# A change to a kernel

A Trainium2 kernel in Tile for eight cores. Each change is traced through the code before it is run; then its result is given, and at the end why.

## The inputs

From the reference program:

~~~python
kernel_name = 'mk_adj_preln_d1_adj_r2_1dba7e'
_drawn_inputs = setup_float32
def setup_float32(seed: int=0):
    np.random.seed(seed)
    _w = jnp.asarray
    def _rec_inputs():
        import jax
        import jax.numpy as jnp
        _gk = jax.random.key(0)
        x = -0.0002928 + 1 * jax.random.normal(jax.random.fold_in(_gk, 1), (4096, 256), jnp.float32)
        _a = jax.random.bernoulli(jax.random.fold_in(_gk, 2), 0.000488281, (4096, 4096))
        _a = jnp.logical_or(_a, jnp.swapaxes(_a, -1, -2))
        _a = jnp.logical_or(_a, jnp.eye(4096, dtype=bool))
        _af = _a.astype(jnp.float32)
        _af = _af * jax.random.uniform(jax.random.fold_in(_gk, 3), (4096, 4096), jnp.float32, 0.05, 1)
        adj = _af
        return (x, adj)
    x, adj = _rec_inputs()
    def _L0_gnn_setup():
        import jax, jax.numpy as jnp
        import numpy as np
        N = 4096
        DIN = 256
        DOUT = 256
        key = jax.random.key(0)
        k1, k2, k3 = jax.random.split(key, 3)
        x = jax.random.normal(k1, (N, DIN), dtype=jnp.float32)
        adj = jax.random.uniform(k2, (N, N), dtype=jnp.float32)
        W = jax.random.normal(k3, (DIN, DOUT), dtype=jnp.float32) * (1.0 / np.sqrt(DIN))
        b = jnp.zeros((DOUT,), dtype=jnp.float32)
        return {'x': x, 'adj': adj, 'W': W, 'b': b}
    _L0_gnn_all = _L0_gnn_setup()
    _L0_gnn_in = {k: v for k, v in _L0_gnn_all.items() if k in ('W', 'b')}
    del _L0_gnn_all
    return {'x': x, 'adj': adj, 'L0_gnn_W': _L0_gnn_in['W'], 'L0_gnn_b': _L0_gnn_in['b']}
def setup_float32(seed=0):
    import zlib
    import numpy as np
    out = dict(_drawn_inputs(seed))
    spreads = {'L0_gnn_b': (0.0, 0.1)}
    factors = {}
    for name, (base, spread) in spreads.items():
        noise = np.random.default_rng([zlib.crc32(name.encode()), seed]).standard_normal(out[name].shape)
        drawn = base * np.exp(spread * noise) if base else spread * noise
        out[name] = jnp.asarray(drawn.astype(out[name].dtype))
    for name, factor in factors.items():
        out[name] = (out[name] * factor).astype(out[name].dtype)
    return out
def setup_inputs():
    return {k: jnp.asarray(v).astype(jnp.bfloat16) for k, v in setup_float32(0).items()}
~~~

## The kernel

This version passes the check below.

~~~python
import numpy as np
import concourse.bass as bass
import concourse.tile as tile
from concourse import mybir
from concourse.libnrt import (
    PhysicalAddress,
    get_dma_mask_from_physical,
    logical_to_physical_core_id,
)
N, D, P = 4096, 256, 128
BF = mybir.dt.bfloat16
F32 = mybir.dt.float32
AF = mybir.ActivationFunctionType
OP = mybir.AluOpType
ET = mybir.EngineType
TINY = 1.3e-35
QMIN = 3.7e-18
def input_shard_spec():
    return {"adj": (("core_b", "hbm", "core_a"), None)}
def kernel(tc, ins, outs):
    nc = tc.nc
    x, adj, W, b = ins["x"], ins["adj"], ins["L0_gnn_W"], ins["L0_gnn_b"]
    out = outs[0]
    cst = np.zeros((P, 292), np.float32)
    cst[:, :128] = np.eye(P)
    cst[:, 128:160] = np.tile(np.eye(32), (4, 1))
    cst[:, 160:164] = np.repeat(np.eye(4), 32, axis=0)
    cst[:4, 164:292] = np.repeat(np.eye(4), 32, axis=1)
    const_d = nc.inline_tensor(cst.astype(mybir.dt.np(BF)), name="const_tab")
    with (
        tc.sbuf_pool(name="const", bufs=1) as cp,
        tc.sbuf_pool(name="big", bufs=1) as bp,
        tc.sbuf_pool(name="work", bufs=2) as wp,
        tc.psum_pool(name="acc", bufs=1) as ap_,
        tc.psum_pool(name="ps", bufs=1) as pp,
        tc.psum_pool(name="small", bufs=1) as sp_,
    ):
        a_nat = [bp.tile([P, 4, 1024], BF, name=f"a_nat{s}") for s in range(4)]
        a_t = [bp.tile([P, 16, P, 2], BF, name=f"a_t{s}") for s in range(4)]
        x_own = bp.tile([P, 4, D], BF, name="x_own")
        x_res = bp.tile([P, 4, D], BF, name="x_res")
        hr = bp.tile([P, 4, D], BF, name="hr")
        ht = bp.tile([P, 8, P], BF, name="ht")
        p_own = [bp.tile([P, D], BF, name=f"p_own{s}") for s in range(4)]
        p_all = [bp.tile([P, 8, D], BF, name=f"p_all{s}") for s in range(4)]
        pg = [bp.tile([P, 8, D], BF, name=f"pg{s}") for s in range(4)]
        rs_all = [bp.tile([4, 8, 32], F32, name=f"rs_all{s}") for s in range(4)]
        gath = [bp.tile([P, 8, D], BF, name=f"gath{s}") for s in range(4)]
        o_sb = [bp.tile([P, D], BF, name=f"o_sb{s}") for s in range(4)]
        parts = [cp.tile([P, 4], F32, name=f"part{s}") for s in range(4)]
        part_b = cp.tile([P, 4], F32, name="part_b")
        d_all = [cp.tile([P, 8], F32, name=f"d_all{s}") for s in range(4)]
        d_own = cp.tile([P, 4], F32, name="d_own")
        bank = [ap_.tile([P, 512], F32, name=f"acc{s}") for s in range(4)]
        acc = [t[:, :D] for t in bank]
        col_ps = sp_.tile([P, 512], F32, name="col_ps")
        row_bank = sp_.tile([P, 128], F32, name="row_bank")
        row_ps = [row_bank[0:4, 32 * s : 32 * s + 32] for s in range(4)]
        pw3 = sp_.tile([P, 512], F32, name="pw3")
        oc = pw3[:, 256:260]
        cbf = cp.tile([P, 292], BF, name="cbf")
        cf = cp.tile([P, 164], F32, name="cf")
        ident = cbf[:, 0:128]
        fold = cf[:, 0:32]
        blk_t = cf[:, 32:36]
        blk = cf[0:4, 36:164]
        fold4 = cp.tile([P, 4, P], BF, name="fold4")
        rsc = cp.tile([P, 4], F32, name="rsc")
        q_own = [cp.tile([4, 32], F32, name=f"q{s}") for s in range(4)]
        w_sb = cp.tile([P, 2, D], BF, name="w_sb")
        b_bc = cp.tile([P, D], BF, name="b_bc")
        ones_c = cp.tile([4, 1], F32, name="ones_c")
        eps = cp.tile([P, 1], F32, name="eps")
        st = cp.tile([P, 4, 6], F32, name="st")
        mv = cp.tile([P, 4, 2], F32, name="mv")
        std = cp.tile([P, 4], F32, name="std")
        rstd = cp.tile([P, 4], F32, name="rstd")
        steps, by = [], {}
        def step(name, eng, dur, deps, prio, fn, at=0.0, lat=0.0):
            by[name] = dict(name=name, eng=eng, dur=dur, deps=list(deps), prio=prio, fn=fn, at=at, lat=lat)
            steps.append(by[name])
        def order():
            free, left, out_ = {}, list(steps), []
            done = {}
            while left:
                best = None
                for o in left:
                    if any(d not in done for d in o["deps"]):
                        continue
                    r = o["at"]
                    for d in o["deps"]:
                        p = by[d]
                        r = max(r, done[d] + p["lat"] + (0.06 if p["eng"] == o["eng"] else 0.16))
                    t = max(r, free.get(o["eng"], 0.0))
                    k = (t, o["prio"])
                    if best is None or k < best[0]:
                        best = (k, o, t)
                (_, _), o, t = best
                out_.append((t, o))
                left.remove(o)
                done[o["name"]] = t + o["dur"]
                free[o["eng"]] = t + o["dur"]
            out_.sort(key=lambda to: to[0])
            return [o for _, o in out_]
        LOAD_AT = (11.8, 14.0, 14.8, 15.6, 16.4, 17.2, 18.45, 20.65, 21.45, 23.7, 24.5, 25.3, 27.5, 28.3, 29.1, 30.0)
        v, sc_, g, pe = nc.vector, nc.scalar, nc.gpsimd, nc.tensor
        a_rows = adj[:, :].rearrange("(m ii s) (q c) -> s m q ii c", m=4, ii=32, s=4, q=4)
        loads = []
        def sync_dep(inst, on, why):
            tc.add_manual_dep(
                inst.ins, on.ins.name,
                mybir.DependencyInfo(mybir.DependencyClass.Sync, mybir.DependencyReason.DATA),
                reason=why,
            )
        def load(eng, s, m):
            ld = eng.dma_start(out=a_nat[s][:, m, :], in_=a_rows[s, m])
            deep = 3 if 5 < len(loads) < 13 else 4
            if len(loads) >= deep:
                sync_dep(ld, loads[-deep], "keep the DMA queues short for the exchanges")
            loads.append(ld)
        def tr(s, m):
            dst = a_t[s][:, :, :, :].rearrange("p t r e -> p t (r e)").bitcast(F32)
            v.transpose(
                dst[:, :, 32 * m : 32 * m + 32].rearrange("p (r c) i -> p r c i", r=8),
                a_nat[s][:, m, :].bitcast(F32).rearrange("p (r i c) -> p r c i", r=8, i=32, c=2),
            )
        first = [0] * 4
        def unit(s, sc, js):
            c, e = divmod(sc, 2)
            for r in js:
                first[s] += 1
                pe.matmul(
                    acc[s], a_t[s][:, 2 * r + c, :, e], pg[sc][:, r, :],
                    start=(first[s] == 1), stop=(first[s] == 32),
                )
        RS = ("AAAA", "TTAA", "TTAA", "AAAH")
        def rs_pe(s, m):
            ms_ = [i for i in range(4) if RS[s][i] == "T"]
            for k in range(2):
                pe.matmul(
                    bank[3][:], fold4[:, m, :], a_nat[s][:, m, 512 * k : 512 * k + 512],
                    start=(m == ms_[0] and k == 0), stop=(m == ms_[-1] and k == 1),
                )
        def rs_act(s, m, lo, hi):
            junk = wp.tile([P, 1024], BF, name="junk", tag="junk")
            sc_.activation(
                junk[:, : hi - lo], a_nat[s][:, m, lo:hi], AF.Copy, accum_out=parts[s][:, m : m + 1]
            )
        def rs_red(s):
            junk = wp.tile([P, 512], BF, name="junk3", tag="junk3")
            sc_.activation(junk[:], bank[3][:], AF.Copy, accum_out=rsc[:, s : s + 1])
        fcs = [cp.tile([P, 32], F32, name=f"fc{s}") for s in range(4)]
        ms = [cp.tile([4, 32], F32, name=f"m{s}") for s in range(4)]
        rcs = [cp.tile([P, 8], F32, name=f"rc{s}") for s in range(4)]
        rco = cp.tile([P, 4], F32, name="rco")
        mos = [cp.tile([4, 4, 32], F32, name=f"mo{s}") for s in range(4)]
        def row_mm(s):
            ops = [(parts[s][:], fold)]
            if "T" in RS[s]:
                ops.append((blk_t, fcs[s][:]))
            if "H" in RS[s]:
                ops.append((part_b[:], fold))
            for k, (lhs, rhs) in enumerate(ops):
                pe.matmul(row_ps[s], lhs, rhs, start=k == 0, stop=k == len(ops) - 1)
        def send(k, dst, src):
            inc = cc.remote_dma_broadcast_einops(
                dst[:], src, remote_sem=cc.sems[k], repeat="R p f -> S p R f"
            )
            cc.wait_inc(cc.sems[k], inc, acquire=[dst[:]])
        def d_tr(s):
            for hh in range(2):
                vw = rs_all[s][:, 4 * hh : 4 * hh + 4, :].rearrange("p q j -> p (q j)")
                pe.transpose(col_ps[:, 8 * s + 4 * hh : 8 * s + 4 * hh + 4], vw, fold[0:4, 0:4])
        def msk(dst, src, rc):
            v.scalar_tensor_tensor(out=dst, in0=src, scalar=QMIN, in1=rc, op0=OP.is_gt, op1=OP.mult)
        def scale(e, s, r):
            src, dst, sca = p_all[s][:, r, :], pg[s][:, r, :], d_all[s][:, r : r + 1]
            if e == "A":
                sc_.activation(dst, src, AF.Copy, scale=sca)
            elif e == "P":
                g.tensor_scalar(out=dst, in0=src, scalar1=sca, scalar2=1.0, op0=OP.mult, op1=OP.mult)
            else:
                v.tensor_scalar(out=dst, in0=src, scalar1=sca, scalar2=None, op0=OP.mult)
        ht_ps = pp.tile([P, 8, P], BF, name="ht_ps")
        pws = {}
        def ln(s):
            v.tensor_scalar(
                out=hr[:, s, :], in0=x_own[:, s, :], scalar1=mv[:, s, 0:1], scalar2=0.0,
                op0=OP.subtract, op1=OP.max,
            )
        def h_tr(s):
            for c in range(2):
                pe.transpose(ht_ps[:, 2 * s + c, :], hr[:, s, 128 * c : 128 * c + 128], ident)
        def p_mm(s):
            pws[s] = (bank[s] if s < 3 else pw3)[:, :D]
            for c in range(2):
                pe.matmul(pws[s], ht[:, 2 * s + c, :], w_sb[:, c, :], start=(c == 0), stop=(c == 1))
        def fold_build():
            v.tensor_copy(cf[:], cbf[:, 128:292])
            for m in range(4):
                v.tensor_copy(fold4[:, m, 32 * m : 32 * m + 32], cbf[:, 128:160])
        X_AT, MM = 12.7, 0.24
        step("fold4", "D", 0.5, [], 0, fold_build, at=11.8)
        for s in range(4):
            gq = s // 2
            step(f"st{s}", "D", 0.335, ["fold4"], 1, lambda s=s: v.bn_stats(out=st[:, s, :], in_=x_own[:, s, :]), at=X_AT)
            step(f"ag{s}", "D", 0.075, [f"st{s}"], 0.9, lambda s=s: v.bn_aggr(out=mv[:, s, :], in_=st[:, s, :]))
            step(f"hr{s}", "D", 0.2, [f"ag{s}"], 0.8, lambda s=s: ln(s))
            step(f"htr{s}", "T", 0.22, [f"hr{s}"], 1, lambda s=s: h_tr(s))
            step(f"pmm{s}", "T", 2 * MM, [f"ht{gq}"], 1 if s < 2 else 14, lambda s=s: p_mm(s), at=13.6)
            step(
                f"pev{s}", "A", 0.36, [f"pmm{s}", f"rstd{gq}"], 1 if s < 2 else 14,
                lambda s=s: sc_.activation(
                    p_own[s][:], pws[s], AF.Copy, scale=rstd[:, s : s + 1]
                ),
            )
            step(
                f"psend{s}", "P", 0.05, [f"pev{s}"] + ([f"rsend{s - 1}"] if s else []), 1,
                lambda s=s: send(s, p_all[s], p_own[s][:]),
            )
            step(f"pdma{s}", f"P{s}", 0.0, [f"psend{s}"], 5, None, lat=3.2)
        for gq in range(2):
            sl = slice(2 * gq, 2 * gq + 2)
            dp = [f"ag{2 * gq}", f"ag{2 * gq + 1}"]
            step(f"std{gq}", "A", 0.2, dp, 0.5, lambda sl=sl: sc_.activation(std[:, sl], mv[:, sl, 1], AF.Sqrt, bias=eps[:]))
            step(f"rstd{gq}", "D", 0.09, [f"std{gq}"], 0.7, lambda sl=sl: v.reciprocal(rstd[:, sl], std[:, sl]))
            step(
                f"ht{gq}", "D", 0.33, [f"htr{2 * gq}", f"htr{2 * gq + 1}"], 0.6,
                lambda gq=gq: v.tensor_copy(ht[:, 4 * gq : 4 * gq + 4, :], ht_ps[:, 4 * gq : 4 * gq + 4, :]),
            )
        for k in range(26):
            step(
                f"warm{k}", "T", 0.2, ["fold4"], 99,
                lambda: pe.matmul(col_ps[:, 256:512], ident, fold4[:, 0:2, :].rearrange("p m i -> p (m i)"), start=True, stop=True),
                at=12.6 + 0.2 * k,
            )
        for n in range(16):
            s, m = divmod(n, 4)
            step(f"ld{n}", f"L{n}", 0.0, [], 6, None, at=LOAD_AT[n])
            step(f"tr{s}{m}", "D", 0.6, [f"ld{n}"], 20 + s, lambda s=s, m=m: tr(s, m))
            kind = RS[s][m]
            if kind == "T":
                prev = [f"rs{s}{m - 1}"] if m else [f"red{s - 1}"] if s and "T" in RS[s - 1] else []
                step(f"rs{s}{m}", "T", 0.53, [f"ld{n}", "fold4"] + prev, 10 + s, lambda s=s, m=m: rs_pe(s, m))
            elif kind == "A":
                step(f"rs{s}{m}", "A", 1.04, [f"ld{n}"], 10 + s, lambda s=s, m=m: rs_act(s, m, 0, 1024))
            else:
                step(f"rs{s}{m}", "A", 0.62, [f"ld{n}"], 10, lambda s=s, m=m: rs_act(s, m, 0, 512))
                step(
                    f"rs{s}{m}b", "D", 0.6, [f"ld{n}"], 5,
                    lambda s=s, m=m: v.tensor_reduce(
                        out=part_b[:, m : m + 1], in_=a_nat[s][:, m, 512:], op=OP.add, axis=mybir.AxisListType.X
                    ),
                )
        plans = ("DDDPDDDP", "DDDPDDPD", "DDDPDDPD", "DDDADDAP")
        cost = {"D": 0.2, "A": 0.4, "P": 0.45}
        for s in range(4):
            rs = [o for o in (f"rs{s}{m}{b_}" for m in range(4) for b_ in ("", "b")) if o in by and RS[s][int(o[3])] != "T"]
            if "T" in RS[s]:
                step(
                    f"red{s}", "A", 0.58, [f"rs{s}{m}" for m in range(4) if RS[s][m] == "T"], 2,
                    lambda s=s: rs_red(s),
                )
                step(
                    f"fc{s}", "A", 0.2, [f"red{s}"], 2,
                    lambda s=s: sc_.activation(fcs[s][:], fold, AF.Copy, scale=rsc[:, s : s + 1]),
                )
                rs.append(f"fc{s}")
            step(f"row{s}", "T", 0.1, rs, 2, lambda s=s: row_mm(s))
            step(
                f"mx{s}", "D", 0.1, [f"row{s}"], 2,
                lambda s=s: v.tensor_scalar(out=ms[s][:], in0=row_ps[s], scalar1=TINY, scalar2=None, op0=OP.max),
            )
            step(f"q{s}", "A", 0.12, [f"mx{s}"], 2, lambda s=s: sc_.activation(q_own[s][:], ms[s][:], AF.Sqrt))
            step(f"rsend{s}", "P", 0.05, [f"q{s}"], 0, lambda s=s: send(4 + s, rs_all[s], q_own[s][:]))
            step(f"rdma{s}", f"R{s}", 0.0, [f"rsend{s}"], 0, None, lat=1.6 if s < 3 else 0.7)
            step(f"dtr{s}", "T", 0.15, [f"rdma{s}"], 2, lambda s=s: d_tr(s))
            step(f"rc{s}", "D", 0.12, [f"dtr{s}"], 2, lambda s=s: v.reciprocal(rcs[s][:], col_ps[:, 8 * s : 8 * s + 8]))
            step(f"d{s}", "D", 0.08, [f"rc{s}"], 2, lambda s=s: msk(d_all[s][:], col_ps[:, 8 * s : 8 * s + 8], rcs[s][:]))
            for r in range(8):
                e = plans[s][r]
                step(
                    f"sc{s}{r}", e, cost[e], [f"d{s}", f"pdma{s}"], 8 + s + r / 10,
                    lambda e=e, s=s, r=r: scale(e, s, r),
                )
            step(
                f"mo{s}", "P", 0.41, [f"q{s}", f"psend{min(s + 1, 3)}"], 30,
                lambda s=s: g.tensor_tensor(
                    mos[s][:], blk.rearrange("p (m i) -> p m i", m=4),
                    q_own[s][:].unsqueeze(1).broadcast_to([4, 4, 32]), op=OP.mult,
                ),
            )
            step(
                f"oc{s}", "T", 0.1, [f"mo{s}"], 30,
                lambda s=s: pe.matmul(
                    oc[:, s : s + 1], mos[s][:].rearrange("p m i -> p (m i)"), ones_c[:], start=True, stop=True
                ),
            )
            for sc in range(4):
                for hf in range(2):
                    js = range(4 * hf, 4 * hf + 4)
                    dp = [f"tr{s}{m}" for m in range(4)] + [f"sc{sc}{r}" for r in js]
                    if s == 3:
                        dp.append("red2")
                    step(f"u{s}{sc}{hf}", "T", 4 * 0.131, dp, 40 + 4 * s + sc, lambda s=s, sc=sc, js=js: unit(s, sc, js))
        step("rco", "D", 0.09, [f"oc{s}" for s in range(4)], 30, lambda: v.reciprocal(rco[:], oc))
        step("down", "D", 0.08, ["rco"], 30, lambda: msk(d_own[:], oc, rco[:]))
        t1s = [cp.tile([P, D], F32, name=f"t1_{s}") for s in range(4)]
        for s in range(4):
            step(
                f"ep{s}", "D", 0.4, [f"u{s}{sc}{hf}" for sc in range(4) for hf in range(2)] + ["down"], 3,
                lambda s=s: v.scalar_tensor_tensor(
                    out=t1s[s][:], in0=acc[s], scalar=d_own[:, s : s + 1], in1=b_bc[:], op0=OP.mult, op1=OP.add
                ),
            )
            step(
                f"eq{s}", "D", 0.34, [f"ep{s}"], 3,
                lambda s=s: v.scalar_tensor_tensor(
                    out=o_sb[s][:], in0=t1s[s][:], scalar=0.0, in1=x_res[:, s, :], op0=OP.max, op1=OP.add
                ),
            )
        with (
            tc.collective(
                replica_groups=[list(range(8))],
                shared_outs=[*[t[:] for t in p_all], *[t[:] for t in rs_all], *[t[:] for t in gath]],
                sems=12,
            ) as cc,
            tc.manual_schedule(engines={ET.PE, ET.DVE, ET.Activation, ET.SP, ET.Pool}),
        ):
            pid = nc.sync.partition_id()
            load(nc.scalar, 0, 0)
            nc.scalar.dma_start(out=cbf[:], in_=const_d[:, :])
            nc.scalar.preload_act_table(AF.Sqrt)
            nc.gpsimd.dma_start(out=w_sb[:], in_=W[:, :].rearrange("(c p) d -> p c d", p=P))
            xq = x[:, :].rearrange("(q u) d -> q u d", q=4)[:, bass.ds(pid * P, P), :]
            nc.sync.dma_start(
                out=x_own[:].rearrange("p s d -> p (s d)"),
                in_=xq.rearrange("q (i s) d -> q i (s d)", s=4),
            )
            for n in range(1, 16):
                load(nc.sync, *divmod(n, 4))
            xr = nc.sync.dma_start(
                out=x_res[:],
                in_=x[bass.ds((pid & 3) * 1024 + (pid & 4) * 128, 512), :].rearrange("(u s) d -> u s d", s=4),
            )
            sync_dep(xr, loads[-1], "after the shard")
            nc.sync.dma_start(out=b_bc[:], in_=b[:].rearrange("(o d) -> o d", o=1).broadcast_to([P, D]))
            v.memset(fold4[:], 0.0)
            v.memset(ones_c[:], 1.0)
            v.memset(eps[:], 1e-5)
            v.memset(part_b[:], 0.0)
            for s in range(4):
                v.memset(parts[s][:], 0.0)
            for o in order():
                if o["fn"] is not None:
                    o["fn"]()
            ov = out[:, :].rearrange("(r u s) d -> s u r d", r=8, s=4, u=P)
            for arm in tc.SwitchCoreId([ET.Pool, ET.SP]):
                lg = arm.logical
                rank, base = lg % 8, lg - lg % 8
                blk_i = 2 * (rank % 4) + rank // 4
                root = logical_to_physical_core_id(base, arm.node_id_4, trn_type="TRN2")
                mask = get_dma_mask_from_physical(arm.pa.phys, root)
                pa = PhysicalAddress.from_phys(root)
                for s in range(4) if rank else ():
                    cc.remote_dma(
                        gath[s][:, blk_i, :], o_sb[s][:], remote_sem=cc.sems[8 + s],
                        pid=pa.pnc, routing_id=pa.rid, dma_engine_mask=mask,
                    )
                if rank == 0:
                    tot = sum(
                        get_dma_mask_from_physical(
                            logical_to_physical_core_id(base + k, arm.node_id_4, trn_type="TRN2"), root
                        ).bit_count()
                        for k in range(1, 8)
                    )
                    for s in range(4):
                        nc.sync.dma_start(out=ov[s, :, 0, :], in_=o_sb[s][:])
                        cc.wait_inc(cc.sems[8 + s], tot, acquire=[gath[s][:, 1:, :]])
                        nc.sync.dma_start(out=ov[s, :, 1:, :], in_=gath[s][:, 1:, :])
~~~

## The check

Each version is built for the chip and then run in the instruction-level simulator with its race detector on. The run must end, and the outputs must be finite and agree with the reference within bounds. A version can fail by a data race, a semaphore race, a deadlock, NaN or inf, wrong values, a read of memory that it has not written, or a refusal by the build. The simulator fills memory that was never written with NaN and refuses most reads of bytes that still belong to an earlier tile. Tile gives a tile its slot at its first write; tiles of one tag take their slots in the order in which the code first writes them, while other ready work may be reordered; a deadlock over slots is found when the kernel is built.

## Change 1, to the kernel above

~~~diff
--- before.py
+++ after.py
@@ -1,3 +1,4 @@
+import re
 import numpy as np
 import concourse.bass as bass
 import concourse.tile as tile
@@ -79,30 +80,63 @@
         def step(name, eng, dur, deps, prio, fn, at=0.0, lat=0.0):
             by[name] = dict(name=name, eng=eng, dur=dur, deps=list(deps), prio=prio, fn=fn, at=at, lat=lat)
             steps.append(by[name])
+        def urgency(n):
+            if n == "fold4":
+                return 0
+            k = re.match(r"[a-z0]*[a-z]", n).group(0)
+            s = int(n[len(k)]) if n[len(k) :] else 0
+            if k in ("st", "ag", "hr", "htr", "pmm", "pev", "psend", "pdma"):
+                if k in ("psend", "pdma") or (k in ("pmm", "pev") and s == 1):
+                    return (1, 5, 9, 12)[s]
+                return 1 if s < 2 else 5
+            if k in ("std", "rstd", "ht"):
+                return 1 if s == 0 else 5
+            c = (2, 6, 9, 12)
+            if k in ("ld", "rs", "red", "fc", "row", "mx", "q", "rsend", "rdma", "dtr", "rc", "d"):
+                return c[s] if k != "ld" else 0
+            if k == "tr":
+                return c[s] + 1
+            if k == "sc":
+                return c[s] + 2
+            if k in ("mo", "oc", "rco0", "down0"):
+                return 14.5
+            if k == "u":
+                sc = int(n[2])
+                top = max(s, sc)
+                if top < 3:
+                    return c[top] + (2.4 if s == top else 2.5)
+                return 15 + 0.1 * s + (0.3 if s == 3 and sc < 3 else 0.4 if s == 3 else 0)
+            return 16 if k in ("ep", "eq") else 99
         def order():
-            free, left, out_ = {}, list(steps), []
-            done = {}
-            while left:
-                best = None
-                for o in left:
-                    if any(d not in done for d in o["deps"]):
-                        continue
-                    r = o["at"]
-                    for d in o["deps"]:
-                        p = by[d]
-                        r = max(r, done[d] + p["lat"] + (0.06 if p["eng"] == o["eng"] else 0.16))
-                    t = max(r, free.get(o["eng"], 0.0))
-                    k = (t, o["prio"])
-                    if best is None or k < best[0]:
-                        best = (k, o, t)
-                (_, _), o, t = best
-                out_.append((t, o))
-                left.remove(o)
+            busy, done, out_ = {}, {}, []
+            for o in steps:
+                o["prio"] = urgency(o["name"])
+            rank_of = {n: k for k, n in enumerate(by)}
+            todo = sorted(steps, key=lambda o: (o["prio"], rank_of[o["name"]]))
+            def place(o):
+                if o["name"] in done:
+                    return
+                r = o["at"]
+                for d in o["deps"]:
+                    p = by[d]
+                    place(p)
+                    gap = 0.13 if p["eng"] == o["eng"] else 0.2 if p["eng"] == "T" else 0.15
+                    if p["eng"] == o["eng"] and p["eng"] in "TP":
+                        gap = 0.0
+                    r = max(r, done[d] + p["lat"] + gap)
+                t = r
+                for lo, hi in sorted(busy.setdefault(o["eng"], [])):
+                    if t + o["dur"] <= lo:
+                        break
+                    t = max(t, hi)
+                busy[o["eng"]].append((t, t + o["dur"]))
                 done[o["name"]] = t + o["dur"]
-                free[o["eng"]] = t + o["dur"]
-            out_.sort(key=lambda to: to[0])
-            return [o for _, o in out_]
-        LOAD_AT = (11.8, 14.0, 14.8, 15.6, 16.4, 17.2, 18.45, 20.65, 21.45, 23.7, 24.5, 25.3, 27.5, 28.3, 29.1, 30.0)
+                out_.append((t, len(out_), o))
+            for o in todo:
+                place(o)
+            out_.sort(key=lambda to: to[:2])
+            return [o for _, _, o in out_]
+        LOAD_AT = (11.8, 14.0, 14.8, 15.6, 16.4, 17.2, 18.5, 20.7, 21.5, 22.3, 24.4, 25.2, 26.1, 27.8, 29.0, 29.9)
         v, sc_, g, pe = nc.vector, nc.scalar, nc.gpsimd, nc.tensor
         a_rows = adj[:, :].rearrange("(m ii s) (q c) -> s m q ii c", m=4, ii=32, s=4, q=4)
         loads = []
@@ -114,7 +148,7 @@
             )
         def load(eng, s, m):
             ld = eng.dma_start(out=a_nat[s][:, m, :], in_=a_rows[s, m])
-            deep = 3 if 5 < len(loads) < 13 else 4
+            deep = 3 if len(loads) > 5 else 4
             if len(loads) >= deep:
                 sync_dep(ld, loads[-deep], "keep the DMA queues short for the exchanges")
             loads.append(ld)
@@ -125,6 +159,7 @@
                 a_nat[s][:, m, :].bitcast(F32).rearrange("p (r i c) -> p r c i", r=8, i=32, c=2),
             )
         first = [0] * 4
+        q_inst = {}
         def unit(s, sc, js):
             c, e = divmod(sc, 2)
             for r in js:
@@ -152,7 +187,7 @@
         fcs = [cp.tile([P, 32], F32, name=f"fc{s}") for s in range(4)]
         ms = [cp.tile([4, 32], F32, name=f"m{s}") for s in range(4)]
         rcs = [cp.tile([P, 8], F32, name=f"rc{s}") for s in range(4)]
-        rco = cp.tile([P, 4], F32, name="rco")
+        rco = cp.tile([P, 4], F32, name="rco0")
         mos = [cp.tile([4, 4, 32], F32, name=f"mo{s}") for s in range(4)]
         def row_mm(s):
             ops = [(parts[s][:], fold)]
@@ -271,9 +306,9 @@
                 f"mx{s}", "D", 0.1, [f"row{s}"], 2,
                 lambda s=s: v.tensor_scalar(out=ms[s][:], in0=row_ps[s], scalar1=TINY, scalar2=None, op0=OP.max),
             )
-            step(f"q{s}", "A", 0.12, [f"mx{s}"], 2, lambda s=s: sc_.activation(q_own[s][:], ms[s][:], AF.Sqrt))
+            step(f"q{s}", "A", 0.12, [f"mx{s}"], 2, lambda s=s: q_inst.__setitem__(s, sc_.activation(q_own[s][:], ms[s][:], AF.Sqrt)))
             step(f"rsend{s}", "P", 0.05, [f"q{s}"], 0, lambda s=s: send(4 + s, rs_all[s], q_own[s][:]))
-            step(f"rdma{s}", f"R{s}", 0.0, [f"rsend{s}"], 0, None, lat=1.6 if s < 3 else 0.7)
+            step(f"rdma{s}", f"R{s}", 0.0, [f"rsend{s}"], 0, None, lat=1.3 if s < 3 else 0.95)
             step(f"dtr{s}", "T", 0.15, [f"rdma{s}"], 2, lambda s=s: d_tr(s))
             step(f"rc{s}", "D", 0.12, [f"dtr{s}"], 2, lambda s=s: v.reciprocal(rcs[s][:], col_ps[:, 8 * s : 8 * s + 8]))
             step(f"d{s}", "D", 0.08, [f"rc{s}"], 2, lambda s=s: msk(d_all[s][:], col_ps[:, 8 * s : 8 * s + 8], rcs[s][:]))
@@ -291,7 +326,7 @@
                 ),
             )
             step(
-                f"oc{s}", "T", 0.1, [f"mo{s}"], 30,
+                f"oc{s}", "T", 0.1, [f"mo{s}", "pev3"], 30,
                 lambda s=s: pe.matmul(
                     oc[:, s : s + 1], mos[s][:].rearrange("p m i -> p (m i)"), ones_c[:], start=True, stop=True
                 ),
@@ -300,15 +335,14 @@
                 for hf in range(2):
                     js = range(4 * hf, 4 * hf + 4)
                     dp = [f"tr{s}{m}" for m in range(4)] + [f"sc{sc}{r}" for r in js]
-                    if s == 3:
-                        dp.append("red2")
+                    dp.append("red2" if s == 3 else f"pev{s}")
                     step(f"u{s}{sc}{hf}", "T", 4 * 0.131, dp, 40 + 4 * s + sc, lambda s=s, sc=sc, js=js: unit(s, sc, js))
-        step("rco", "D", 0.09, [f"oc{s}" for s in range(4)], 30, lambda: v.reciprocal(rco[:], oc))
-        step("down", "D", 0.08, ["rco"], 30, lambda: msk(d_own[:], oc, rco[:]))
+        step("rco0", "D", 0.09, [f"oc{s}" for s in range(4)], 30, lambda: v.reciprocal(rco[:], oc))
+        step("down0", "D", 0.08, ["rco0"], 30, lambda: msk(d_own[:], oc, rco[:]))
         t1s = [cp.tile([P, D], F32, name=f"t1_{s}") for s in range(4)]
         for s in range(4):
             step(
-                f"ep{s}", "D", 0.4, [f"u{s}{sc}{hf}" for sc in range(4) for hf in range(2)] + ["down"], 3,
+                f"ep{s}", "D", 0.4, [f"u{s}{sc}{hf}" for sc in range(4) for hf in range(2)] + ["down0"], 3,
                 lambda s=s: v.scalar_tensor_tensor(
                     out=t1s[s][:], in0=acc[s], scalar=d_own[:, s : s + 1], in1=b_bc[:], op0=OP.mult, op1=OP.add
                 ),
@@ -339,12 +373,6 @@
             )
             for n in range(1, 16):
                 load(nc.sync, *divmod(n, 4))
-            xr = nc.sync.dma_start(
-                out=x_res[:],
-                in_=x[bass.ds((pid & 3) * 1024 + (pid & 4) * 128, 512), :].rearrange("(u s) d -> u s d", s=4),
-            )
-            sync_dep(xr, loads[-1], "after the shard")
-            nc.sync.dma_start(out=b_bc[:], in_=b[:].rearrange("(o d) -> o d", o=1).broadcast_to([P, D]))
             v.memset(fold4[:], 0.0)
             v.memset(ones_c[:], 1.0)
             v.memset(eps[:], 1e-5)
@@ -354,6 +382,12 @@
             for o in order():
                 if o["fn"] is not None:
                     o["fn"]()
+            xr = nc.sync.dma_start(
+                out=x_res[:],
+                in_=x[bass.ds((pid & 3) * 1024 + (pid & 4) * 128, 512), :].rearrange("(u s) d -> u s d", s=4),
+            )
+            sync_dep(xr, q_inst[3], "after the last exchange of row sums")
+            nc.sync.dma_start(out=b_bc[:], in_=b[:].rearrange("(o d) -> o d", o=1).broadcast_to([P, D]))
             ov = out[:, :].rearrange("(r u s) d -> s u r d", r=8, s=4, u=P)
             for arm in tc.SwitchCoreId([ET.Pool, ET.SP]):
                 lg = arm.logical
~~~

### Trace

1. The diff, hunk by hunk.
- `import re`: no buffer.
- `urgency` and a new `order()`: the emission order of all steps on PE, DVE, Activation and Pool. `LOAD_AT` values change, model only.
- `load`: `deep` stays 3 for n = 13, 14, 15 (manual edges among SP loads).
- `q_inst = {}`: a Python dict.
- `rco` tile gets the name `rco0`, [128, 4] F32, 16 bytes per partition.
- `q{s}` stores its instruction in `q_inst`; `rdma` latencies change, model only.
- `oc{s}` gains dep `pev3` (bank `pw3`); `u{s}..` gains `pev{s}` for s < 3 (`bank[0..2]`).
- Steps renamed `rco0`, `down0`.
- DMAs into `x_res` and `b_bc` leave the place before the memsets and now stand after `for o in order()`, with `xr` tied to `q_inst[3]`.

2. `urgency` parsing. The pattern `[a-z0]*[a-z]` must end on a letter. For "st0" it backtracks to "st" and s = 0; for "rs00" it gives "rs", s = 0; for "u312" it gives "u", s = 3, and `n[2]` = "1" is sc. "rco0" gives "rco", which is not in the tuple that lists "rco0", so it returns 99. "ld9" has s = 9, but `c[s] if k != "ld" else 0` does not index c. "warm25" yields s = 2 and returns 99. "rs33b" gives "rs" with s = 3. No exception arises; a priority of 99 for `rco0` only delays it until `ep0` pulls it in through `place`.

3. Does the new `order()` respect deps? `place` recurses into each dep first and takes r at least as large as `done[d]`, so an emitted step has t no earlier than the end of its deps. The sort is on (t, index), and index grows after deps are placed. Equal times therefore still come out dep first. Last trip: `eq3` follows `ep3`, which follows all `u3..` and `down0`. Deps hold.

4. Accumulation groups under the new order. Can `bank[0]` hold a P product while `unit(0, ...)` opens its group? `p_mm(0)` writes `bank[0][:, :256]`, `pev0` reads it, and `dp.append("red2" if s == 3 else f"pev{s}")` puts every u0 step after `pev0`. The first unit emitted has `first[s] == 1`, and so start=True, and the 32nd has stop, because the count is taken at emission: 8 steps of 4 matmuls. Middle trip, s = 2: same with `pev2`.
`bank[3]`: rs11 waits for rs10, `red1` for both, rs20 for `red1`, `red2` for rs21, and u3 for `red2`. Sequential groups.

5. `pw3` holds the P product of s = 3 in columns 0-255 and `oc` in 256-259. A start matmul clears the written bits of the whole 2 KiB bank on the 32-partition quadrants it writes, as the Trainium skill states under PSUM. If an `oc` matmul fell between the c = 0 and c = 1 matmuls of `p_mm(3)` the sum would be lost, but both matmuls are issued inside one `fn`, and `oc` now needs `pev3`. The four `oc` columns are single matmuls, so cleared bits cost them nothing.

6. `col_ps`: warm matmuls write columns 256-511, `d_tr` writes columns 8s to 8s+7. None accumulates across instructions. `row_mm` issues its 1 or 2 matmuls in one step, in `row_bank`. Nothing is lost there.

7. Exchanges. `send` for P uses sems 0-3, for row sums 4-7; `gath` uses 8-11. The indices are untouched and each send has its own semaphore. `psend{s}` still needs `rsend{s-1}`, and every core emits the same Pool order. No circular wait comes from this.

8. `sync_dep(xr, q_inst[3], ...)`. `q3` is in `steps`, so the lambda has run inside the loop and `q_inst[3]` exists when it is read. It gives the DMA a wait on an Activation instruction, and nothing on the path to `q3` reads `x_res`. No cycle from this edge.

9. Who writes `b_bc` before its first read? The readers are the `ep{s}` steps: `in0=acc[s], scalar=d_own[:, s : s + 1], in1=b_bc[:]`. They run in `for o in order(): ... o["fn"]()`. The sole writer is `nc.sync.dma_start(out=b_bc[:], ...)`, which now comes after that loop. No memset touches `b_bc`: the memsets cover `fold4`, `ones_c`, `eps`, `part_b`, `parts`.

10. Does dependency tracking still put the write first? Dependencies are derived from the order in which the accesses are traced. Before the change the DMA came first, and `ep0` had a read-after-write wait on it. Now `ep0` is traced first, finds no earlier writer of `b_bc`, and gets no wait; the later DMA becomes a write after four reads and must wait for `ep3`. The DMA issued from SP thus lands only after all four `ep` reads. The order is definite, in the wrong direction.

11. `x_res` likewise: `eq{s}` reads `in1=x_res[:, s, :]` inside the loop, and `xr` is traced afterwards. The manual edge only says q3 before xr; it does not say xr before `eq0`. The edge from the tracker is eq0..eq3 before xr. Could the manual edge make the DMA early? It adds a wait and removes none.

12. Is there a way for those bytes to hold data anyway? `b_bc` is a one-buffer tile with its own name and no prior writer, so at `ep0` it has not had a first write at all and not even a slot from one. The read is of memory never written, on every schedule. With NaN fill the value would go on into `t1s`, but the read itself comes first.

13. Remaining: `deep` = 3 for loads 13-15 ties load n to load n-3, all earlier, so no cycle. `rco0` is written by `reciprocal` and read by `msk(d_own[:], oc, rco[:])` with dep `rco0`. The edges hold.

14. Weighing. Scheduling order, PSUM groups and semaphores close by the lines above. The moved loads leave `ep0` reading `b_bc`, and `eq0` reading `x_res`, before any write in traced order; this is certain on every schedule. `b_bc` is met first. A build-time refusal of the unwritten tile would be the same fault. The forecast is a failure by a read of never-written memory.

Verdict before the run: it reads memory that it has not written, or goes out of bounds (chance of passing: 3 in 100).

### Result

The version read memory that it had not written, or went out of bounds.

~~~text
concourse.bass_interp.WorkerFailure: Worker process crashed during simulation: 1 (exit code 1), 2 (exit code 1), 3 (exit code 1), 4 (exit code 1), 5 (exit code 1), 6 (exit code 1), 7 (exit code 1), 8 (exit code 1)
Worker 1 raised RuntimeError: Attempt to read data for sbuf tensor b_bc_174 (id: 61) accessed memory that's uninitialized
(The other workers' errors are in this exception's `raised`, and on stderr.)
~~~

## Trying a fix

Steps 9, 10 and 12 found this fault: worker 1's `b_bc_174` (id 61) is the `b_bc` of step 9, and step 11 covers `x_res`. Both loads must be traced after `q3` fills `q_inst[3]` but before `ep0`, so directly behind `q3` inside the loop.

~~~diff
--- before.py
+++ after.py
@@ -383,10 +383,11 @@
                 if o["fn"] is not None:
                     o["fn"]()
-            xr = nc.sync.dma_start(
-                out=x_res[:],
-                in_=x[bass.ds((pid & 3) * 1024 + (pid & 4) * 128, 512), :].rearrange("(u s) d -> u s d", s=4),
-            )
-            sync_dep(xr, q_inst[3], "after the last exchange of row sums")
-            nc.sync.dma_start(out=b_bc[:], in_=b[:].rearrange("(o d) -> o d", o=1).broadcast_to([P, D]))
+                if o["name"] == "q3":
+                    xr = nc.sync.dma_start(
+                        out=x_res[:],
+                        in_=x[bass.ds((pid & 3) * 1024 + (pid & 4) * 128, 512), :].rearrange("(u s) d -> u s d", s=4),
+                    )
+                    sync_dep(xr, q_inst[3], "after the last exchange of row sums")
+                    nc.sync.dma_start(out=b_bc[:], in_=b[:].rearrange("(o d) -> o d", o=1).broadcast_to([P, D]))
             ov = out[:, :].rearrange("(r u s) d -> s u r d", r=8, s=4, u=P)
             for arm in tc.SwitchCoreId([ET.Pool, ET.SP]):
~~~

Every `ep{s}` needs `u{s}3` steps, which reach `q3` through `sc3`, `d3`, `rc3`, `dtr3`, `rdma3` and `rsend3`. Both loads are therefore traced before all their readers. All shard loads already precede them on SP, so the wait on `q3` closes no cycle, and no tile is added. The remaining risk is a fault in the new order that the first failure hid; the dependencies recounted make that unlikely. Chance of passing: 91 in 100.

The patched version passed the check.

The run confirms, in the simulator only, as the patched version was not run on a chip, that the loads now precede their readers. The patch cures the fault and gives up no part of the change. "Both loads must be traced after `q3` fills `q_inst[3]`" holds for `xr` alone; `b_bc` does not use it. "All shard loads already precede them on SP" is false: `load(nc.scalar, 0, 0)` issues one from Activation, the other 15 from SP.

## Why change 1 failed

The rule is that a tile's write must stand in program order before its first read, because dependencies follow the order in which accesses are written. It comes from the code order and the message. Before the change both loads stood ahead of the memsets and of `for o in order()`, so each reader found an earlier writer. On a chip (not run) the bias and residual would be whatever SBUF held, so results would be harmed too.

The trace in hindsight. Steps 9 and 10 decided it, and both hold. Step 2 is right that "rco0" parses to "rco" and gets 99, because the pattern must end on a letter; the same holds for "down0", which the step leaves out. The `x_res` fault of step 11 comes from the same move, and the patched version mends both. Its passing run bears out, in the simulator only, steps 3 to 7 on order, banks and exchanges, since the patch leaves the emission order of the steps, the banks and the sends alone.

To carry over. When a load is moved below a loop that emits deferred steps, find every reader of its tile inside those steps and check that the load is still written before the first of them; a manual edge to some other instruction does not put it there.
